# A change to a kernel

A Trainium2 kernel in raw Bass. Each change is traced through the code before it is run; then its result is given, and at the end why.

## The inputs

From the reference program:

~~~python
kernel_name = 'mk_seq_preln_d1_jaxref_r8_6383b8'
~~~

The reference program's inputs, by name, type and shape:

~~~text
L0_attn_x: float32 [8, 512, 128]
L0_attn_Wq: float32 [128, 128]
L0_attn_bq: float32 [128]
L0_attn_Wk: float32 [128, 128]
L0_attn_bk: float32 [128]
L0_attn_Wv: float32 [128, 128]
L0_attn_bv: float32 [128]
L0_attn_q_scale: float32 [8]
L0_attn_q_bias: float32 [8]
L0_attn_k_scale: float32 [8]
L0_attn_k_bias: float32 [8]
L0_attn_v_scale: float32 [8]
L0_attn_v_bias: float32 [8]
L0_attn_Wo: float32 [128, 128]
L0_attn_bo: float32 [128]
L0_ffn_w_gate: int32 [384, 128]
L0_ffn_w_up: int32 [384, 128]
L0_ffn_w_down: int32 [128, 384]
~~~

## The kernel

This version passes the check below. Parts that the changes do not touch are left out, as marked.

~~~python
import numpy as np
import concourse.bass as bass
from concourse import mybir
from contextlib import ExitStack
F32 = mybir.dt.float32
F16 = mybir.dt.float16
I32 = mybir.dt.int32
ALU = mybir.AluOpType
ACT = mybir.ActivationFunctionType
AX = mybir.AxisListType
B, S, D = 8, 512, 128
NH, HD = 16, 8
HID = 384
P = 128
NT = S // P
NF = HID // P
NG = 4
NU = NG * NT
STRIP = 32
HC = HD + 1
NO = 2
SLOTS = 4
SHIFT_SLOT = SLOTS - 1
SHIFT_UNITS = (2.0 ** 15, 2.0 ** 5, 1.0)
SHIFTS = len(SHIFT_UNITS)
LN_EPS, HEAD_EPS = 1e-5, 1e-6
W_SCALE = float(np.float32(1.0 / 127.0))
SCORE_BOUND = 60.0
RSQRT_SEED = float(0x5F3759DF)
EXPONENT = 0x7F800000
UNIT = float(1 << 23)
# ... lines 32 to 38 stand in the diff
        7: ["b_x2T"], 8: ["b_g0"], 9: ["b_u0"], 10: ["c_OT0", "b_g1"], 11: ["b_u1"],
# ... lines 40 to 53 stand in the diff
    def same_bank(p):
        return BANK[p] == BANK[piece]
# ... lines 56 to 72 left out
def wait_apart(eng, sem, value, passed):
    at_least(eng, sem, value)
    eng.sem_inc(passed, 1)
def build(nc, x_d, Wq_d, bq_d, Wk_d, bk_d, Wv_d, bv_d, qs_d, qb_d, ks_d, kb_d, vs_d, vb_d, Wo_d, bo_d,
          wg_d, wu_d, wd_d, parts_d, out_d):
    ctx = ExitStack()
    with ctx:
        def sb(name, shape, dt=F32):
            return ctx.enter_context(nc.sbuf_tensor(name, shape, dt))
        def ps(name, shape, dt=F32):
            return ctx.enter_context(nc.psum_tensor(name, shape, dt))
        def sem(name):
            return ctx.enter_context(nc.semaphore(name))
        ident = sb("ident", [P, P])
        wraw = sb("wraw", [P, 6, D])
        head_sum = sb("head_sum", [P, 6 * NH])
        wqkv = sb("wqkv", [P, 6, D])
        affine = sb("affine", [P, 6])
        q_aff = sb("q_aff", [P, 2])
# ... lines 92 to 96 left out
        wg_i = sb("wg_i", [P, NF, D], I32)
        wu_i = sb("wu_i", [P, NF, D], I32)
        wd_i = sb("wd_i", [P, NF, D], I32)
        wg_f = sb("wg_f", [P, NF, D])
        wu_f = sb("wu_f", [P, NF, D])
        wd_f = sb("wd_f", [P, NF, D])
# ... lines 103 to 105 left out
        neg_half = sb("neg_half", [P, NT])
        prm = sb("prm", [P, 4, HD])
# ... lines 108 to 113 stand in the diff
        expo_top = sb("expo_top", [P, 1])
        top_half = sb("top_half", [P, 1])
        joint_raw = sb("joint_raw", [P, 1], I32)
        joint = sb("joint", [P, 1], I32)
        unscale = sb("unscale", [P, 1], I32)
        aff2 = sb("aff2", [P, 4])
        aff_size = sb("aff_size", [P, 2])
        aff_expo = sb("aff_expo", [P, 2], I32)
        expo_gap = sb("expo_gap", [P, 1])
        joint_half = sb("joint_half", [P, 1])
        factor_raw = sb("factor_raw", [P, 1], I32)
        factors = sb("factors", [P, 2], I32)
        k_aff = sb("k_aff", [P, 2])
        shift_four = sb("shift_four", [P, NH // 2, HD])
        shift_pick = sb("shift_pick", [P, HD])
# ... lines 129 to 134 stand in the diff
        rs1 = sb("rs1", [P, NT])
        xn = sb("xn", [P, NT, D])
        xnT = sb("xnT", [P, S])
# ... lines 138 to 143 left out
        hv = sb("hv", [P, 3, NT, NH])
        hy = sb("hy", [P, 3, NT, NH])
# ... lines 146 to 148 left out
        parts = sb("parts", [P, 2, 2, S], F16)
        qst = sb("qst", [P, NG, S], F16)
        kst = sb("kst", [P, NG, S], F16)
        vaug = sb("vaug", [P, NT, NH, STRIP])
# ... lines 153 to 155 left out
        on = sb("on", [P, NT, D])
# ... lines 157 to 172 left out
        y = sb("y", [P, NT, D])
        scores = ps("scores", [P, 4, S])
# ... lines 175 to 182 stand in the diff
        parts_stored = sem("parts_stored")
        stackA_loaded = sem("stackA_loaded")
# ... lines 185 to 188 left out
        passed = sem("passed")
        filled = sem("filled")
# ... lines 191 to 196 stand in the diff
        bo2_done = sem("bo2_done")
        wT_filled = sem("wT_filled")
        wT_copied = sem("wT_copied")
        bound_step = sem("bound_step")
        flag_ready = sem("flag_ready")
        shift_step = sem("shift_step")
        shift_filled = sem("shift_filled")
        shift_stored = sem("shift_stored")
# ... lines 205 to 210 stand in the diff
        rs1_done = sem("rs1_done")
        xn_done = sem("xn_done")
        xT_filled = sem("xT_filled")
        xnT_done = sem("xnT_done")
# ... lines 215 to 223 left out
        hv_done = sem("hv_done")
        hv_v_done = sem("hv_v_done")
        seed_done = sem("seed_done")
        newton = sem("newton")
        rsqrt_done = sem("rsqrt_done")
# ... lines 229 to 231 left out
        part_done = sem("part_done")
# ... lines 233 to 269 left out
        read_out.update({f"g{j}": (ga_done, NF, j) for j in range(NF)})
        read_out.update({f"u{j}": (h_done, NF, j) for j in range(NF)})
# ... lines 272 to 278 stand in the diff
        x2Ts = [side[:, 2, :], oacc[:, :]]
        last_gates = [scores[:, j, :] for j in range(NF)]
        last_ups = [scores[:, 3, :], side[:, 0, :], side[:, 1, :]]
        last_downs = [oacc[:, 0:D], side[:, 2, 0:D], scores[:, 0, 0:D], scores[:, 1, 0:D]]
# ... lines 283 to 294 stand in the diff
                    wait_apart(sp, stackB_loaded, 16 * STACK_DMAS * b, passed)
                for part, places in enumerate(PLACES):
                    wait_apart(sp, part_done, 2 * b + part + 1, passed)
                    for which, slot, step, n in places:
                        src = parts[:, part:part + 1, which, :]
# ... lines 300 to 305 stand in the diff
                for which, stack in ((0, qst), (1, kst)):
                    src = parts_d[which].rearrange("(c q) r s -> (q r) c s", c=NG)
                    sp.dma_start(stack[:, 2 * half:2 * half + 2, :], src[:, 2 * half:2 * half + 2, :])\
                      .then_inc(loaded, 16)
            def load_res(b):
                wait_apart(sp, xbo_done, b, passed)
                sp.dma_start(x_res[:, :, :], x_t[b, :, :, :]).then_inc(xres_loaded, 16)
# ... lines 313 to 315 left out
            def shift_rows(i):
                sp.wait_ge(mx_part_done, SHIFTS * (i + 1))
# ... lines 318 to 321 left out
                sp.wait_ge(maxes_stored, 16 * NH * (i + 1))
                sp.dma_start(qst[:, :, :], parts_d[0].rearrange("(c q) r s -> (q r) c s", c=NG)).then_inc(shift_loaded, 16)
                sp.wait_ge(shift_loaded, 16 * (i + 1))
# ... lines 325 to 343 stand in the diff
            load_res(0)
# ... lines 345 to 353 stand in the diff
            def turn(i, phase):
                load_stack(i, 1, stackB_loaded)
# ... lines 356 to 378 left out
        def _(pool):
# ... lines 380 to 395 left out
            def residual(b):
                pool.wait_ge(xres_loaded, 16 * (b + 1))
                at_least(pool, x2_done, b)
                pool.tensor_tensor(out=x_bo[:, :, :], in0=x_res[:, :, :],
# ... lines 400 to 411 stand in the diff
                    .then_inc(shift_step, 1)
                pool.wait_ge(shift_step, 1)
# ... lines 414 to 426 left out
                pool.wait_ge(shift_step, 8)
                pool.tensor_tensor(out=shift_col[:, 0:1], in0=shift_col[:, 0:1], in1=shift_col[:, 2:3], op=ALU.add)\
# ... lines 429 to 437 stand in the diff
                if "a" in PHASES[phase]:
                    v_squares(i + 1)
                if "b" in PHASES[phase]:
# ... lines 441 to 446 stand in the diff
            turn(B - 2, "near")
            turn(B - 1, "last")
# ... lines 449 to 452 left out
        def _(act):
            for k, src in enumerate((Wq_d, Wk_d, Wv_d)):
# ... lines 455 to 464 stand in the diff
            def copy_o(b, o):
                act.wait_ge(pv_done, NU * b + NU // NO * (o + 1))
                at_least(act, OT_filled, NO * b + o)
                act.activation(osb[:, :], oacc[:, :], ACT.Copy).then_inc(osb_done, 1)
# ... lines 469 to 488 stand in the diff
                    kt = u % NT
                    at_least(act, pv_done, NU * i + u - NT + 1)
                    for c in range(2):
                        act.wait_ge(qk_done, 2 * NU * i + 2 * u + c + 1)
                        act.activation(probs[:, kt, 2 * c:2 * c + 2, :], scores[:, 2 * c:2 * c + 2, :], ACT.Exp,
                                       scale=unscale[:, 0:1].bitcast(F32)).then_inc(exp_done, 1)
                        if c == 0 and u == NU // NO + 1:
# ... lines 496 to 502 stand in the diff
                        tanh(i - 1, j, side[:, BANK[f"b_g{j}"], :])
            turn(0, "first")
# ... lines 505 to 509 left out
            act.wait_ge(pv_done, NU * B)
# ... lines 511 to 516 left out
        def _(pe):
            pe.wait_ge(filled, 3)
            for _ in range(WARM_UP):
                pe.matmul(scores[:, 3, 0:P], ident[:, :], ident[:, :], start=True, stop=True)
            def prepare_later_weights():
                for m, w in enumerate((wg_f, wu_f, wd_f)):
                    pe.wait_ge(ints_floated, m + 1)
# ... lines 524 to 530 stand in the diff
                    done, per_sequence, place = read_out[p[2:]]
                    at_least(pe, done, per_sequence * b + place + 1)
                return side[:, BANK[piece], :]
            def transposes(dst, src, tiles=range(NT)):
                for k, t in enumerate(tiles):
                    last = pe.transpose(dst[:, k * P:(k + 1) * P], src(t), ident[:, :])
                return last
            def strips(out, weights, moving, start=True, stop=True):
                for c in range(NG):
                    cols = slice(STRIP * c, STRIP * (c + 1))
# ... lines 541 to 607 left out
            def row_max_scores(i):
# ... lines 609 to 616 left out
                wait_apart(pe, mx_taken, NH * NT * (i + 1), passed)
                pe.transpose(scores[0:NH * NT, 0, 0:P], mx[:, :, :], ident[:, :]).then_inc(mxT_filled, 1)
                pe.wait_ge(shift_loaded, 16 * (i + 1))
# ... lines 620 to 642 stand in the diff
                        piece(name, i, [] if name in SECOND_HALVES else occupants_before(phase, i, name))
                    if u >= 1 or phase != "first":
# ... lines 645 to 683 left out
            for j in range(NF):
                pe.wait_ge(h_done, NF * (B - 1) + j + 1)
                for t in range(NT):
                    down = pe.matmul(last_downs[t], hT[:, j, t * P:(t + 1) * P], wdT[:, j, :],
                                     start=(j == 0), stop=(j == NF - 1))
                    if j == NF - 1:
# ... lines 690 to 709 stand in the diff
                dve.wait_ge(bo2_filled, 1)
                dve.tensor_tensor(out=bo2_row[:, :], in0=scores[:, 3, 0:D], in1=bo_row[:, :], op=ALU.add)\
                   .then_inc(bo2_done, 1)
            def score_bound():
                steps = [0]
                def link(ins):
                    steps[0] += 1
                    ins.then_inc(bound_step, 1)
                    dve.wait_ge(bound_step, steps[0])
                dve.wait_ge(prm_loaded, 64)
# ... lines 720 to 722 left out
                link(dve.scalar_tensor_tensor(out=bnd[:, 4:6], in0=bnd[:, 0:2], scalar=float(HD), in1=bnd[:, 2:4],
                                              op0=ALU.mult, op1=ALU.add))
# ... lines 725 to 757 stand in the diff
                    dve.bn_stats(stats[:, t, :], src[:, t, :]).then_inc(stats_done, 1)
                for t in tiles:
                    wait_apart(dve, stats_done, NT * b + t + 1, passed)
                    dve.bn_aggr(mv[:, t, :], stats[:, t, :]).then_inc(mv_done, 1)
            def norm_apply(b, src, dst, mv, rs, rs_done, done, half=None):
                tiles, n = (range(NT), 0) if half is None else (half_tiles[half], half)
                dve.wait_ge(rs_done, b + 1 + n)
# ... lines 765 to 774 stand in the diff
                   .then_inc(xnT_done, 1)
            def centred(b, w):
                name, sem_f = (("e_q", q_filled), ("e_k", k_filled))[w]
                dve.wait_ge(sem_f, b + 1)
                dve.tensor_tensor(out=qk_c[:, w, :, :],
                                  in0=side[:, BANK[name], :].rearrange("p (t d) -> p t d", t=NT),
                                  in1=wqkv[:, 3 + w, :].unsqueeze(1).broadcast_to((P, NT, D)), op=ALU.add)\
                   .then_inc(qkc_done, 1)
            def centred_v(b):
                dve.wait_ge(v_filled, b + 1)
                at_least(dve, vaugB_done, b)
                dve.tensor_tensor(out=v_c[:, :, :],
                                  in0=side[:, BANK["a_v"], :].rearrange("p (t d) -> p t d", t=NT),
                                  in1=wqkv[:, 5, :].unsqueeze(1).broadcast_to((P, NT, D)), op=ALU.add)\
                   .then_inc(vc_done, 1)
            def sums_v(b):
                dve.wait_ge(vsq_done, b + 1)
                dve.reduce_sum(v_sum[:, :], v_sq[:, :, :].rearrange("p t (h d) -> p (t h) d", d=HD), AX.X)\
                   .then_inc(vsum_done, 1)
                dve.wait_ge(vsum_done, b + 1)
                dve.tensor_scalar(hv[:, 2, :, :].rearrange("p t h -> p (t h)"), v_sum[:, :], 1.0 / HD, HEAD_EPS,
                                  ALU.mult, ALU.add).then_inc(hv_v_done, 1)
            def sums_qk(b):
                dve.wait_ge(qksq_done, 2 * (b + 1))
                dve.reduce_sum(qk_sum[:, :], qk_sq[:, :, :, :].rearrange("p w t (h d) -> p (w t h) d", d=HD), AX.X)\
                   .then_inc(qksum_done, 1)
# ... lines 801 to 832 stand in the diff
                                      in1=hy[:, w, :, :].rearrange("p t h -> p (t h)").unsqueeze(2)
                                      .broadcast_to((P, NT * NH, HD)), op=ALU.mult).then_inc(qkn_done, 1)
            def affined(b, w):
                name = ("a_rq", "a_rk")[w]
                dve.wait_ge(r_filled, 2 * b + w + 1)
                sc, bi = ((q_aff[:, 0:1], q_aff[:, 1:2]), (k_aff[:, 0:1], k_aff[:, 1:2]))[w]
                dve.tensor_scalar(qk_f[:, w, :], side[:, BANK[name], :], sc, bi, ALU.mult, ALU.add).then_inc(qkf_done, 1)
            def first_part(b):
                at_least(dve, parts_stored, 16 * PART_DMAS * b)
                dve.wait_ge(qkf_done, 2 * (b + 1))
                dve.tensor_copy(parts[:, 0, :, :], qk_f[:, :, :]).then_inc(part_done, 1)
            def second_part(b):
                dve.wait_ge(part_done, 2 * b + 1)
                dve.tensor_tensor(out=parts[:, 1, :, :], in0=qk_f[:, :, :], in1=parts[:, 0, :, :], op=ALU.subtract)\
                   .then_inc(part_done, 1)
# ... lines 848 to 854 stand in the diff
                    last = dve.tensor_tensor(out=vaug[:, :, hs, HC * k:HC * k + HD], in0=v,
                                             in1=hy[:, 2, :, hs].unsqueeze(3).broadcast_to((P, NT, NG, HD)),
                                             op=ALU.mult)
                last.then_inc(vaugA_done if half == 0 else vaugB_done, 1)
            def divide(b, half):
# ... lines 860 to 909 left out
            def row_maxima(i):
# ... lines 911 to 920 left out
                dve.scalar_tensor_tensor(out=mx_rest[:, :], in0=mx_parts[:, 0, :], scalar=-SHIFT_UNITS[0], in1=top,
                                         op0=ALU.mult, op1=ALU.add).then_inc(mx_rest_done, 1)
# ... lines 923 to 925 left out
                dve.wait_ge(mx_part_done, n + 2)
# ... lines 927 to 969 stand in the diff
                    fill_v(i, 1)
# ... lines 971 to 997 left out
                if behind:
# ... lines 999 to 1013 stand in the diff
                    silu_up(i - 1, 2)
# ... lines 1015 to 1080 left out
    parts = nc.dram_tensor("parts_dram", (2, P, SLOTS, S), F16, kind="Internal").ap()
# ... lines 1082 to 1085 left out
~~~

## The check

Each version is built for the chip and then run in the instruction-level simulator with its race detector on. The run must end, and the outputs must be finite and agree with the reference within bounds. A version can fail by a data race, a semaphore race, a deadlock, NaN or inf, wrong values, a read of memory that it has not written, or a refusal by the build. The simulator fills memory that was never written with NaN and refuses most reads of bytes that still belong to an earlier tile. The race detector takes semaphore waits and drains, with what follows from them, as order. Queue order serves between TensorE's matmuls and transposes, except in the row-tile case below; on another engine it does not order a compute instruction's write after an earlier compute instruction's read, whatever the distance. It also counts as data races, when nothing orders them, two engines on one PSUM bank and 32-partition quadrant, reads included; two matmuls from different row tiles of one tiling mode into one bank and quadrant; and two Pool instructions in which different Q7 cores both read or both write the same 16 partitions, the cores being counted from each operand's start partition. A wait on an engine's compute instruction covers its earlier compute instructions. Most reads of SBUF or PSUM bytes last written under another tensor's name are refused, padding included.

## Change 1, to the kernel above

~~~diff
--- before.py
+++ after.py
@@ -32,7 +32,7 @@
 BIAS = 127
 TOP = 12
 PLACES = [[(0, 0, 1, 2), (1, 0, 2, 2)], [(0, 2, 1, 1), (1, 1, 1, 1)]]
-WARM_UP = 10
+WARM_UP = 18
 STACK_DMAS = 2
 PART_DMAS = sum(len(p) for p in PLACES)
 SIDE = {0: ["a_v"], 1: ["a_rq"], 2: ["b_OT1", "a_rk"], 3: ["b_onT", "e_xT"], 4: ["b_Wo"], 5: ["e_q"], 6: ["e_k"],
@@ -40,14 +40,18 @@
         12: ["b_g2"], 13: ["b_u2"], 14: ["b_d0"], 15: ["b_d1"]}
 BANK = {"a_v": 1, "a_rq": 2, "b_OT1": 0, "a_rk": 1, "b_onT": 2, "e_xT": 0, "b_Wo": 1, "e_q": 2, "e_k": 0, "b_x2T": 1,
         "b_g0": 2, "b_u0": 0, "c_OT0": 2, "b_g1": 1, "b_u1": 0, "b_g2": 1, "b_u2": 2, "b_d0": 0}
+FIRST_SIDE = {1: ["f_xT"], 2: ["f_q"], 3: ["f_k"], 4: ["a_v"], 6: ["e_xT"], 8: ["a_rq"], 9: ["a_rk", "e_q"], 10: ["e_k"],
+              11: ["c_OT0"]}
+BANK.update({"f_xT": 0, "f_q": 2, "f_k": 0})
 SECOND_HALVES = {"b_d1": "b_d0"}
-SIDE_ORDER = [p for u in range(NU) for p in SIDE.get(u, []) if p not in SECOND_HALVES]
-PHASES = {"first": "ace", "loop": "abce", "near": "abc", "last": "bc"}
-TURNS_AHEAD = {"e": 2, "a": 1, "c": 0, "b": -1}
-PROLOGUE = [("e_xT", -2), ("a_v", -1), ("e_q", -2), ("e_k", -2), ("a_rq", -1), ("a_rk", -1),
-            ("e_xT", -1), ("e_q", -1), ("e_k", -1)]
+PHASES = {"first": "face", "loop": "abce", "near": "abc", "last": "bc"}
+TURNS_AHEAD = {"e": 2, "f": 1, "a": 1, "c": 0, "b": -1}
+PROLOGUE = [("e_xT", -2), ("e_q", -2), ("e_k", -2), ("a_v", -1), ("a_rq", -1), ("a_rk", -1)]
+def slots_of(phase):
+    return FIRST_SIDE if phase == "first" else SIDE
 def pieces_of(phase):
-    return [p for p in SIDE_ORDER if p[0] in PHASES[phase]]
+    return [p for u in range(NU) for p in slots_of(phase).get(u, [])
+            if p[0] in PHASES[phase] and p not in SECOND_HALVES]
 def sequence_of(piece, i):
     return i + TURNS_AHEAD[piece[0]]
 def occupants_before(phase, i, piece):
@@ -108,6 +112,7 @@
         prm2 = sb("prm2", [P, 4, HD])
         bnd = sb("bnd", [P, 8])
         flag = sb("flag", [P, 1], I32)
+        prm_sq = sb("prm_sq", [P, 4, HD])
         size = sb("size", [P, 2, HD])
         expo = sb("expo", [P, 2, HD], I32)
         expo_sum = sb("expo_sum", [P, HD])
@@ -129,6 +134,7 @@
         shift_col = sb("shift_col", [P, 3])
         shift_fill = sb("shift_fill", [P, 2, S], F16)
         x_in = sb("x_in", [P, NT, D])
+        x_in1 = sb("x_in1", [P, NT, D])
         stats1 = sb("stats1", [P, NT, 6])
         mv1 = sb("mv1", [P, NT, 2])
         ve1 = sb("ve1", [P, NT])
@@ -175,8 +181,11 @@
         oacc = ps("oacc", [P, S])
         side = ps("side", [P, 3, S])
         w_loaded = sem("w_loaded")
+        b_loaded = sem("b_loaded")
+        group_loaded = sem("group_loaded")
         prm_loaded = sem("prm_loaded")
         wi_loaded = sem("wi_loaded")
+        qk_aff_loaded = sem("qk_aff_loaded")
         aux_loaded = sem("aux_loaded")
         x_loaded = sem("x_loaded")
         xres_loaded = sem("xres_loaded")
@@ -191,6 +200,7 @@
         consts = sem("consts")
         head_sums_done = sem("head_sums_done")
         w_centred = sem("w_centred")
+        squares_own = sem("squares_own")
         small_done = sem("small_done")
         ints_floated = sem("ints_floated")
         bo2_filled = sem("bo2_filled")
@@ -205,6 +215,7 @@
         shift_cleared = sem("shift_cleared")
         size_step = sem("size_step")
         unscale_done = sem("unscale_done")
+        qk_aff_done = sem("qk_aff_done")
         stats1_done = sem("stats1_done")
         mv1_done = sem("mv1_done")
         ve1_done = sem("ve1_done")
@@ -272,7 +283,7 @@
         x_t = x_d.rearrange("b (p t) d -> b p t d", t=NT)
         out_t = out_d.rearrange("b (p t) d -> b p t d", t=NT)
         head_vec = [qs_d, qb_d, ks_d, kb_d, vs_d, vb_d]
-        N_W, N_AUX = 3 + 3, 6 + 2
+        N_W, N_QK_AFF, N_AUX = 3, 4, 2 + 2
         OTs = [side[:, 1, :], side[:, 0, :]]
         onTs = [scores[:, 1, :], scores[:, 2, :]]
         Wos = [scores[:, 0, :], scores[:, 3, :]]
@@ -283,12 +294,25 @@
         HALF_TILES = NT // 2
         half_cols = [slice(0, S // 2), slice(S // 2, S)]
         half_tiles = [range(0, HALF_TILES), range(HALF_TILES, NT)]
+        def store_own_parts(eng, which):
+            for part, places in enumerate(PLACES):
+                eng.wait_ge(part_done, part + 1)
+                for w, slot, step, n in places:
+                    if w == which:
+                        src = parts[:, part:part + 1, which, :]
+                        eng.dma_start(parts_d[which, :, slot:slot + step * (n - 1) + 1:step, :],
+                                      src if n == 1 else src.broadcast_to((P, n, S))).then_inc(parts_stored, 16)
+        def load_first_groups(eng, which, stack):
+            eng.wait_ge(parts_stored, 16 * PART_DMAS)
+            src = parts_d[which].rearrange("(c q) r s -> (q r) c s", c=NG)
+            for g, loaded in ((0, group_loaded), (1, stackA_loaded)):
+                eng.dma_start(stack[:, g, :], src[:, g, :]).then_inc(loaded, 16)
         block = ctx.enter_context(nc.Block())
         @block.sync
         def _(sp):
             def load_x(b):
                 if not (isinstance(b, int) and b == 0):
-                    wait_apart(sp, xn_done, NT * b, passed)
+                    wait_apart(sp, xn_done, NT * (1 if isinstance(b, int) and b == 2 else b), passed)
                 sp.dma_start(x_in[:, :, :], x_t[b, :, :, :]).then_inc(x_loaded, 16)
             def store_parts(b):
                 if not (isinstance(b, int) and b == 0):
@@ -300,6 +324,8 @@
                         sp.dma_start(parts_d[which, :, slot:slot + step * (n - 1) + 1:step, :],
                                      src if n == 1 else src.broadcast_to((P, n, S))).then_inc(parts_stored, 16)
             def load_stack(b, half, loaded):
+                if isinstance(b, int) and b == 0:
+                    assert half == 1
                 wait_apart(sp, parts_stored, 16 * PART_DMAS * (b + 1), passed)
                 if not (isinstance(b, int) and b == 0):
                     wait_apart(sp, qk_done, 2 * NU * b - (NU if half == 0 else 0), passed)
@@ -325,19 +351,22 @@
                 sp.dma_start(parts_d[0, :, SHIFT_SLOT, :], shift_fill[:, 0, :]).then_inc(shift_cleared, 16)
                 wait_apart(sp, shift_cleared, 16 * (i + 1), passed)
             load_x(0)
-            sp.wait_ge(w_loaded, 16 * N_W)
+            for k, src in enumerate(head_vec[:4]):
+                sp.dma_start(prm[:, k, :], src.rearrange("(a n) -> a n", a=1).broadcast_to((P, HD)))\
+                  .then_inc(prm_loaded, 16)
+            def load_affine(k, loaded):
+                sp.dma_start(affine[:, k:k + 1],
+                             head_vec[k].rearrange("(a d b) -> a d b", a=1, b=1).broadcast_to((NH, HD, 1)))\
+                  .then_inc(loaded, 16)
+            for k in range(4):
+                load_affine(k, qk_aff_loaded)
+            sp.dma_start(x_in1[:, :, :], x_t[1, :, :, :]).then_inc(x_loaded, 16)
             for dst, src in ((wg_i, wg_d.rearrange("(j p) d -> p j d", p=P)),
                              (wu_i, wu_d.rearrange("(j p) d -> p j d", p=P)),
                              (wd_i, wd_d.rearrange("p (j h) -> p j h", j=NF))):
                 sp.dma_start(dst[:, :, :], src).then_inc(wi_loaded, 16)
-            load_x(1)
-            for k, src in enumerate(head_vec[:4]):
-                sp.dma_start(prm[:, k, :], src.rearrange("(a n) -> a n", a=1).broadcast_to((P, HD)))\
-                  .then_inc(prm_loaded, 16)
-            for k, src in enumerate(head_vec):
-                sp.dma_start(affine[:, k:k + 1],
-                             src.rearrange("(a d b) -> a d b", a=1, b=1).broadcast_to((NH, HD, 1)))\
-                  .then_inc(aux_loaded, 16)
+            for k in range(4, 6):
+                load_affine(k, aux_loaded)
             sp.dma_start(wo_raw[:, :], Wo_d).then_inc(aux_loaded, 16)
             sp.dma_start(bo_row[:, :], bo_d.rearrange("(a n) -> a n", a=1).broadcast_to((P, D)))\
               .then_inc(aux_loaded, 16)
@@ -345,9 +374,9 @@
             sp.wait_ge(shift_filled, 2)
             for which in range(2):
                 sp.dma_start(parts_d[which, :, SHIFT_SLOT, :], shift_fill[:, which, :]).then_inc(shift_stored, 16)
-            store_parts(0)
+            store_own_parts(sp, 0)
             sp.wait_ge(shift_stored, 32)
-            load_stack(0, 0, stackA_loaded)
+            load_first_groups(sp, 0, qst)
             load_x(2)
             sp.wait_ge(flag_ready, 1)
             needs_max = sp.value_load(flag[0:1, 0:1], min_val=0, max_val=1)
@@ -400,12 +429,43 @@
                                    in1=bo2_row[:, :].unsqueeze(1).broadcast_to((P, NT, D)), op=ALU.add)\
                     .then_inc(xbo_done, 1)
             norm_power(0, mv1, ve1, rs1, mv1_done, ve1_done, rs1_done)
-            pool.memset(vaug[:, :, :, :], 0.0).then_inc(filled, 1)
-            pool.wait_ge(filled, 4)
-            for k in range(2):
-                ones = vaug[:, :, :, HC * k + HD].rearrange("p t (o k j) -> p k (t o) j", k=2, j=NG)[:, k, :, :]
-                pool.memset(ones, 1.0).then_inc(consts, 1)
             pool.memset(shift_fill[:, 0, :], 0.0).then_inc(shift_filled, 1)
+            def factors_of_scores():
+                steps = [0]
+                def link(ins):
+                    steps[0] += 1
+                    ins.then_inc(size_step, 1)
+                    pool.wait_ge(size_step, steps[0])
+                pool.wait_ge(prm_loaded, 64)
+                link(pool.tensor_tensor(out=prm_sq[:, :, :], in0=prm[:, :, :], in1=prm[:, :, :], op=ALU.mult))
+                link(pool.tensor_tensor(out=size[:, :, :], in0=prm_sq[:, 0:4:2, :], in1=prm_sq[:, 1:4:2, :], op=ALU.add))
+                link(pool.tensor_scalar(expo[:, :, :], size[:, :, :].bitcast(I32), EXPONENT, None, ALU.bitwise_and))
+                link(pool.tensor_tensor(out=expo_sum[:, :], in0=expo[:, 0, :], in1=expo[:, 1, :], op=ALU.add))
+                n = HD // 2
+                while n:
+                    out = expo_sum[:, 0:n] if n > 1 else expo_top[:, :]
+                    link(pool.tensor_tensor(out=out, in0=expo_sum[:, 0:n], in1=expo_sum[:, n:2 * n], op=ALU.max))
+                    n //= 2
+                link(pool.tensor_scalar(top_half[:, :], expo_top[:, :], 102 * UNIT, -0.5, ALU.max, ALU.mult))
+                link(pool.tensor_scalar(joint_raw[:, :], top_half[:, :], (2 * TOP + 2 * BIAS) * UNIT, None, ALU.add))
+                link(pool.tensor_scalar(joint[:, :], joint_raw[:, :], EXPONENT, None, ALU.bitwise_and))
+                pool.tensor_scalar(unscale[:, :], joint[:, :], -1.0, 2 * BIAS * UNIT, ALU.mult, ALU.add)\
+                    .then_inc(unscale_done, 1)
+                pool.wait_ge(qk_aff_loaded, 16 * N_QK_AFF)
+                link(pool.tensor_tensor(out=aff2[:, :], in0=affine[:, 0:4], in1=affine[:, 0:4], op=ALU.mult))
+                link(pool.tensor_tensor(out=aff_size[:, :], in0=aff2[:, 0:4:2], in1=aff2[:, 1:4:2], op=ALU.add))
+                link(pool.tensor_scalar(aff_expo[:, :], aff_size[:, :].bitcast(I32), EXPONENT, None, ALU.bitwise_and))
+                link(pool.tensor_tensor(out=expo_gap[:, :], in0=aff_expo[:, 1:2], in1=aff_expo[:, 0:1], op=ALU.subtract))
+                link(pool.tensor_scalar(expo_gap[:, :], expo_gap[:, :], 0.25, 0.5 * BIAS * UNIT, ALU.mult, ALU.add))
+                link(pool.tensor_scalar(joint_half[:, :], joint[:, :], 0.5, None, ALU.mult))
+                link(pool.tensor_tensor(out=factor_raw[:, :], in0=expo_gap[:, :], in1=joint_half[:, :], op=ALU.add))
+                link(pool.tensor_scalar(factors[:, 0:1], factor_raw[:, :], EXPONENT, None, ALU.bitwise_and))
+                link(pool.tensor_scalar(factor_raw[:, :], joint[:, :], BIAS * UNIT, None, ALU.add))
+                link(pool.tensor_tensor(out=factors[:, 1:2], in0=factor_raw[:, :], in1=factors[:, 0:1], op=ALU.subtract))
+                pool.tensor_scalar(q_aff[:, :], affine[:, 0:2], factors[:, 0:1].bitcast(F32), HD ** -0.5,
+                                   ALU.mult, ALU.mult).then_inc(qk_aff_done, 1)
+                pool.tensor_scalar(k_aff[:, :], affine[:, 2:4], factors[:, 1:2].bitcast(F32), None, ALU.mult)\
+                    .then_inc(qk_aff_done, 1)
             def shift_units():
                 rows = ident[:, :].rearrange("p (h d) -> p h d", d=HD)
                 pool.tensor_tensor(out=shift_four[:, :, :], in0=rows[:, 0:8, :], in1=rows[:, 8:16, :], op=ALU.add)\
@@ -429,9 +489,15 @@
                     .then_inc(shift_step, 1)
                 pool.wait_ge(shift_step, 9)
                 pool.tensor_copy(shift_fill[:, 1, :], shift_col[:, 0:1].broadcast_to((P, S))).then_inc(shift_filled, 1)
+            factors_of_scores()
             shift_units()
+            pool.wait_ge(xn_done, NT)
+            pool.memset(vaug[:, :, :, :], 0.0).then_inc(filled, 1)
+            pool.wait_ge(filled, 4)
+            for k in range(2):
+                ones = vaug[:, :, :, HC * k + HD].rearrange("p t (o k j) -> p k (t o) j", k=2, j=NG)[:, k, :, :]
+                pool.memset(ones, 1.0).then_inc(consts, 1)
             norm_power(1, mv1, ve1, rs1, mv1_done, ve1_done, rs1_done)
-            pool.wait_ge(bo2_done, 1)
             def turn(i, phase):
                 if "e" in PHASES[phase]:
                     norm_power(i + 2, mv1, ve1, rs1, mv1_done, ve1_done, rs1_done)
@@ -441,6 +507,7 @@
                     residual(i - 1)
                     norm_power(i - 1, mv2, ve2, rs2, mv2_done, ve2_done, rs2_done)
             turn(0, "first")
+            pool.wait_ge(bo2_done, 1)
             turn(1, "loop")
             with pool.Fori(2, B - 2) as i:
                 turn(i, "loop")
@@ -455,10 +522,11 @@
                 act.dma_start(wraw[:, k, :], src).then_inc(w_loaded, 16)
             for k, src in enumerate((bq_d, bk_d, bv_d)):
                 act.dma_start(wraw[:, 3 + k, :], src.rearrange("(a n) -> a n", a=1).broadcast_to((P, D)))\
-                   .then_inc(w_loaded, 16)
-            act.wait_ge(wi_loaded, 48)
-            for dst, src, factor in ((wg_f, wg_i, W_SCALE), (wu_f, wu_i, W_SCALE), (wd_f, wd_i, W_SCALE / 2)):
-                act.activation(dst[:, :, :], src[:, :, :], ACT.Copy, scale=factor).then_inc(ints_floated, 1)
+                   .then_inc(b_loaded, 16)
+            def floats():
+                act.wait_ge(wi_loaded, 48)
+                for dst, src, factor in ((wg_f, wg_i, W_SCALE), (wu_f, wu_i, W_SCALE), (wd_f, wd_i, W_SCALE / 2)):
+                    act.activation(dst[:, :, :], src[:, :, :], ACT.Copy, scale=factor).then_inc(ints_floated, 1)
             def tanh(b, j, gate):
                 act.wait_ge(g_filled, NF * b + j + 1)
                 act.activation(th[:, j, :], gate, ACT.Tanh, scale=0.5).then_inc(tanh_done, 1)
@@ -469,20 +537,21 @@
             def square(b, w):
                 act.wait_ge(qkc_done, 2 * b + w + 1)
                 act.activation(qk_sq[:, w, :, :], qk_c[:, w, :, :], ACT.Square).then_inc(qksq_done, 1)
+            square(0, 0)
+            square(0, 1)
             act.wait_ge(vc_done, 1)
             act.activation(v_sq[:, :, :], v_c[:, :, :], ACT.Square).then_inc(vsq_done, 1)
-            square(0, 0)
-            square(0, 1)
+            floats()
             for m, wT in enumerate((wgT, wuT, wdT)):
                 act.wait_ge(wT_filled, m + 1)
                 act.activation(wT[:, :, :], scores[:, m, 0:NF * P].rearrange("p (j d) -> p j d", j=NF), ACT.Copy)\
                    .then_inc(wT_copied, 1)
-            act.wait_ge(xT_filled, 2)
-            act.activation(xnT[:, :], side[:, BANK["e_xT"], :], ACT.Copy).then_inc(xnT_done, 1)
-            square(1, 0)
-            square(1, 1)
+            store_own_parts(act, 1)
+            act.wait_ge(shift_stored, 32)
+            load_first_groups(act, 1, kst)
             act.wait_ge(unscale_done, 1)
             SQUARES_AT = {6: 0, 7: 1}
+            FIRST_SQUARES_AT = {3: (1, 0), 4: (1, 1), 10: (2, 0), 11: (2, 1)}
             TANH_AT = {8: 0, 10: 1, 12: 2}
             def turn(i, phase):
                 for u in range(NU):
@@ -496,7 +565,9 @@
                             copy_o(i, 0)
                     if u == 0 and "b" in PHASES[phase]:
                         copy_o(i - 1, 1)
-                    if "e" in PHASES[phase] and u in SQUARES_AT:
+                    if phase == "first" and u in FIRST_SQUARES_AT:
+                        square(*FIRST_SQUARES_AT[u])
+                    if phase == "loop" and u in SQUARES_AT:
                         square(i + 2, SQUARES_AT[u])
                     if "b" in PHASES[phase] and u in TANH_AT:
                         j = TANH_AT[u]
@@ -524,7 +595,7 @@
                     for j in range(NF):
                         last = pe.transpose(scores[:, m, j * P:(j + 1) * P], w[:, j, :], ident[:, :])
                     last.then_inc(wT_filled, 1)
-                pe.wait_ge(small_done, 4)
+                pe.wait_ge(small_done, 2)
                 pe.matmul(scores[:, 3, 0:D], vb_rep[:, :], wo_raw[:, :], start=True, stop=True).then_inc(bo2_filled, 1)
             def bank_free(occupants, piece):
                 for p, b in occupants:
@@ -620,23 +691,29 @@
             for k, (name, turn_before) in enumerate(PROLOGUE):
                 if k == 1:
                     pe.wait_ge(w_centred, 1)
-                if name == "a_rq":
-                    prepare_later_weights()
                 piece(name, turn_before, occupant_in_prologue(k))
+            prepare_later_weights()
             pe.wait_ge(wT_copied, 3)
             pe.wait_ge(bo2_done, 1)
             pe.wait_ge(flag_ready, 1)
             needs_max = pe.value_load(flag[0:1, 0:1], min_val=0, max_val=1)
             def turn(i, phase):
-                pe.wait_ge(stackA_loaded, 16 * STACK_DMAS * (i + 1))
+                if phase == "first":
+                    pe.wait_ge(group_loaded, 32)
+                else:
+                    pe.wait_ge(stackA_loaded, 16 * STACK_DMAS * (i + 1))
                 with pe.If(needs_max > 0):
+                    if phase == "first":
+                        pe.wait_ge(stackA_loaded, 16 * STACK_DMAS)
                     pe.wait_ge(stackB_loaded, 16 * STACK_DMAS * (i + 1))
                     at_least(pe, exp_done, 2 * NU * i)
                     row_max_scores(i)
                 for u in range(NU):
+                    if phase == "first" and u == NT:
+                        pe.wait_ge(stackA_loaded, 16 * STACK_DMAS)
                     if u == NU // 2:
                         pe.wait_ge(stackB_loaded, 16 * STACK_DMAS * (i + 1))
-                    todo = [p for p in SIDE[u] if p[0] in PHASES[phase]]
+                    todo = [p for p in slots_of(phase).get(u, []) if p[0] in PHASES[phase]]
                     scores_of(i, u, 0)
                     scores_of(i, u, 1)
                     for name in todo:
@@ -690,20 +767,21 @@
                         down.then_inc(d_filled, 1)
         @block.vector
         def _(dve):
+            def centre(rows, loaded, n, k):
+                dve.wait_ge(loaded, 16 * n)
+                heads = wraw[:, rows, :].rearrange("p k (h d) -> p (k h) d", d=HD)
+                sums = head_sum[:, 3 * NH * k:3 * NH * (k + 1)]
+                dve.reduce_sum(sums, heads, AX.X).then_inc(head_sums_done, 1)
+                dve.wait_ge(head_sums_done, k + 1)
+                dve.scalar_tensor_tensor(out=wqkv[:, rows, :].rearrange("p k (h d) -> p (k h) d", d=HD),
+                                         in0=sums.unsqueeze(2).broadcast_to((P, 3 * NH, HD)),
+                                         scalar=-1.0 / HD, in1=heads, op0=ALU.mult, op1=ALU.add).then_inc(w_centred, 1)
             def centre_weights():
-                dve.wait_ge(w_loaded, 16 * N_W)
-                heads = wraw[:, :, :].rearrange("p k (h d) -> p (k h) d", d=HD)
-                dve.reduce_sum(head_sum[:, :], heads, AX.X).then_inc(head_sums_done, 1)
-                dve.wait_ge(head_sums_done, 1)
-                dve.scalar_tensor_tensor(out=wqkv[:, :, :].rearrange("p k (h d) -> p (k h) d", d=HD),
-                                         in0=head_sum[:, :].unsqueeze(2).broadcast_to((P, 6 * NH, HD)),
-                                         scalar=-1.0 / HD, in1=heads, op0=ALU.mult, op1=ALU.add).then_inc(w_centred, 1)
+                centre(slice(0, 3), w_loaded, N_W, 0)
+            def centre_biases():
+                centre(slice(3, 6), b_loaded, 3, 1)
             def prepare_small():
                 dve.wait_ge(aux_loaded, 16 * N_AUX)
-                dve.tensor_scalar(q_aff[:, :], affine[:, 0:2], factors[:, 0:1].bitcast(F32), HD ** -0.5,
-                                  ALU.mult, ALU.mult).then_inc(small_done, 1)
-                dve.tensor_scalar(k_aff[:, :], affine[:, 2:4], factors[:, 1:2].bitcast(F32), None, ALU.mult)\
-                   .then_inc(small_done, 1)
                 dve.tensor_copy(vb_rep[:, :], affine[:, 5:6].broadcast_to((P, P))).then_inc(small_done, 1)
                 dve.tensor_scalar(wo[:, :], wo_raw[:, :], affine[:, 4:5], None, ALU.mult).then_inc(small_done, 1)
             def output_bias():
@@ -725,33 +803,6 @@
                 link(dve.tensor_tensor(out=bnd[:, 6:7], in0=bnd[:, 4:5], in1=bnd[:, 5:6], op=ALU.mult))
                 link(dve.tensor_scalar(bnd[:, 7:8], bnd[:, 6:7], SCORE_BOUND ** 2 * HD / 4, -1.0, ALU.is_le, ALU.mult))
                 dve.tensor_scalar(flag[:, :], bnd[:, 7:8], 1.0, None, ALU.add).then_inc(flag_ready, 1)
-            def score_factors():
-                steps = [0]
-                def link(ins):
-                    steps[0] += 1
-                    ins.then_inc(size_step, 1)
-                    dve.wait_ge(size_step, steps[0])
-                dve.wait_ge(bound_step, 1)
-                link(dve.tensor_tensor(out=size[:, :, :], in0=prm2[:, 0:4:2, :], in1=prm2[:, 1:4:2, :], op=ALU.add))
-                link(dve.tensor_scalar(expo[:, :, :], size[:, :, :].bitcast(I32), EXPONENT, None, ALU.bitwise_and))
-                link(dve.tensor_tensor(out=expo_sum[:, :], in0=expo[:, 0, :], in1=expo[:, 1, :], op=ALU.add))
-                link(dve.reduce_max(expo_top[:, :], expo_sum[:, :], AX.X))
-                link(dve.tensor_scalar(top_half[:, :], expo_top[:, :], 102 * UNIT, -0.5, ALU.max, ALU.mult))
-                link(dve.tensor_scalar(joint_raw[:, :], top_half[:, :], (2 * TOP + 2 * BIAS) * UNIT, None, ALU.add))
-                link(dve.tensor_scalar(joint[:, :], joint_raw[:, :], EXPONENT, None, ALU.bitwise_and))
-                dve.tensor_scalar(unscale[:, :], joint[:, :], -1.0, 2 * BIAS * UNIT, ALU.mult, ALU.add)\
-                   .then_inc(unscale_done, 1)
-                dve.wait_ge(aux_loaded, 16 * N_AUX)
-                link(dve.tensor_tensor(out=aff2[:, :], in0=affine[:, 0:4], in1=affine[:, 0:4], op=ALU.mult))
-                link(dve.tensor_tensor(out=aff_size[:, :], in0=aff2[:, 0:4:2], in1=aff2[:, 1:4:2], op=ALU.add))
-                link(dve.tensor_scalar(aff_expo[:, :], aff_size[:, :].bitcast(I32), EXPONENT, None, ALU.bitwise_and))
-                link(dve.tensor_tensor(out=expo_gap[:, :], in0=aff_expo[:, 1:2], in1=aff_expo[:, 0:1], op=ALU.subtract))
-                link(dve.tensor_scalar(joint_half[:, :], joint[:, :], 0.5, 0.5 * BIAS * UNIT, ALU.mult, ALU.add))
-                link(dve.scalar_tensor_tensor(out=factor_raw[:, :], in0=expo_gap[:, :], scalar=0.25,
-                                              in1=joint_half[:, :], op0=ALU.mult, op1=ALU.add))
-                link(dve.tensor_scalar(factors[:, 0:1], factor_raw[:, :], EXPONENT, None, ALU.bitwise_and))
-                link(dve.scalar_tensor_tensor(out=factors[:, 1:2], in0=joint[:, :], scalar=BIAS * UNIT,
-                                              in1=factors[:, 0:1], op0=ALU.add, op1=ALU.subtract))
             def norm_stats(b, src, stats, mv, src_ready, stats_done, mv_done, tiles=range(NT)):
                 src_ready()
                 for t in tiles:
@@ -765,10 +816,12 @@
                 for t in tiles:
                     dve.tensor_scalar(dst[:, t, :], src[:, t, :], mv[:, t, 0:1], rs[:, t:t + 1],
                                       ALU.subtract, ALU.mult).then_inc(done, 1)
+            def x_source(b):
+                return x_in1 if isinstance(b, int) and b == 1 else x_in
             def ln1_stats(b):
-                norm_stats(b, x_in, stats1, mv1, lambda: dve.wait_ge(x_loaded, 16 * (b + 1)), stats1_done, mv1_done)
+                norm_stats(b, x_source(b), stats1, mv1, lambda: dve.wait_ge(x_loaded, 16 * (b + 1)), stats1_done, mv1_done)
             def ln1_apply(b):
-                norm_apply(b, x_in, xn, mv1, rs1, rs1_done, xn_done)
+                norm_apply(b, x_source(b), xn, mv1, rs1, rs1_done, xn_done)
             def copy_xT(b):
                 dve.wait_ge(xT_filled, b + 1)
                 dve.tensor_copy(xnT[:, :], side[:, BANK["e_xT"], :])\
@@ -801,32 +854,31 @@
                 dve.wait_ge(qksum_done, b + 1)
                 dve.tensor_scalar(hv[:, 0:2, :, :].rearrange("p w t h -> p (w t h)"), qk_sum[:, :], 1.0 / HD, HEAD_EPS,
                                   ALU.mult, ALU.add).then_inc(hv_done, 1)
-            def variances(b, v_ready, with_qk=True):
-                if with_qk:
-                    dve.wait_ge(hv_done, b + 1)
-                dve.wait_ge(hv_v_done, v_ready)
-                dve.tensor_scalar(hy[:, :, :, :].bitcast(I32), hv[:, :, :, :].bitcast(I32), -0.5, RSQRT_SEED,
-                                  ALU.mult, ALU.add).then_inc(seed_done, 1)
-                dve.wait_ge(seed_done, b + 1)
-                newton_step(b, 0)
+            n_qk = 2 * NT * NH
             v_all, y_all, t_all = (z[:, :, :, :].rearrange("p w t h -> p (w t h)") for z in (hv, hy, ht))
-            def newton_step(b, k):
+            RUN_OF_QK, RUN_OF_V = slice(0, n_qk), slice(n_qk, n_qk + NT * NH)
+            def newton_step(run, k, cols):
                 def step(ins, n):
                     ins.then_inc(newton, 1)
-                    dve.wait_ge(newton, 8 * b + 3 * k + n)
-                step(dve.tensor_tensor(out=t_all, in0=y_all, in1=y_all, op=ALU.mult), 1)
-                step(dve.scalar_tensor_tensor(out=t_all, in0=t_all, scalar=-0.5, in1=v_all,
-                                              op0=ALU.mult, op1=ALU.mult), 2)
+                    dve.wait_ge(newton, 8 * run + 3 * k + n)
+                v, y, t = v_all[:, cols], y_all[:, cols], t_all[:, cols]
+                step(dve.tensor_tensor(out=t, in0=y, in1=y, op=ALU.mult), 1)
+                step(dve.scalar_tensor_tensor(out=t, in0=t, scalar=-0.5, in1=v, op0=ALU.mult, op1=ALU.mult), 2)
+                last = dve.scalar_tensor_tensor(out=y, in0=t, scalar=1.5, in1=y, op0=ALU.add, op1=ALU.mult)
                 if k < 2:
-                    step(dve.scalar_tensor_tensor(out=y_all, in0=t_all, scalar=1.5, in1=y_all,
-                                                  op0=ALU.add, op1=ALU.mult), 3)
-            def rsqrt_end(b):
-                newton_step(b, 1)
-                newton_step(b, 2)
-                dve.scalar_tensor_tensor(out=y_all, in0=t_all, scalar=1.5, in1=y_all, op0=ALU.add, op1=ALU.mult)\
-                   .then_inc(rsqrt_done, 1)
+                    step(last, 3)
+                else:
+                    last.then_inc(rsqrt_done, 1)
+            def rsqrt_begin(run, cols=slice(0, n_qk + NT * NH)):
+                dve.tensor_scalar(y_all[:, cols].bitcast(I32), v_all[:, cols].bitcast(I32), -0.5, RSQRT_SEED,
+                                  ALU.mult, ALU.add).then_inc(seed_done, 1)
+                dve.wait_ge(seed_done, run + 1)
+                newton_step(run, 0, cols)
+            def rsqrt_end(run, cols=slice(0, n_qk + NT * NH)):
+                newton_step(run, 1, cols)
+                newton_step(run, 2, cols)
             def heads_normed(b):
-                dve.wait_ge(rsqrt_done, b + 1)
+                dve.wait_ge(rsqrt_done, 1 if isinstance(b, int) and b == 0 else b + 2)
                 for w in range(2):
                     dve.tensor_tensor(out=qk_n[:, w, :, :].rearrange("p t (h d) -> p (t h) d", d=HD),
                                       in0=qk_c[:, w, :, :].rearrange("p t (h d) -> p (t h) d", d=HD),
@@ -848,7 +900,7 @@
             def fill_v(b, half):
                 at_least(dve, pv_done, NU * b - (NU // 2 if half == 0 else 0))
                 if half == 0:
-                    dve.wait_ge(rsqrt_done, 1 if isinstance(b, int) and b == 0 else b + 2)
+                    dve.wait_ge(rsqrt_done, 2 if isinstance(b, int) and b == 0 else b + 3)
                 for k in range(2):
                     hs = slice(NG * (2 * half + k), NG * (2 * half + k + 1))
                     v = v_c[:, :, :].rearrange("p t (h d) -> p t h d", d=HD)[:, :, hs, :]
@@ -927,43 +979,71 @@
                 dve.scalar_tensor_tensor(out=mx_parts[:, 2, :], in0=mx_parts[:, 1, :], scalar=-SHIFT_UNITS[1],
                                          in1=mx_rest[:, :], op0=ALU.mult, op1=ALU.add).then_inc(mx_part_done, 1)
             ln1_stats(0)
+            centre_weights()
             ln1_apply(0)
-            centre_weights()
             copy_xT(0)
-            ln1_stats(1)
-            centred_v(0)
+            centre_biases()
+            dve.wait_ge(w_centred, 2)
             centred(0, 0)
             centred(0, 1)
-            score_bound()
-            score_factors()
-            sums_v(0)
+            centred_v(0)
             sums_qk(0)
-            variances(0, 1)
-            prepare_small()
-            rsqrt_end(0)
+            dve.wait_ge(hv_done, 1)
+            rsqrt_begin(0, RUN_OF_QK)
+            rsqrt_end(0, RUN_OF_QK)
             heads_normed(0)
-            ln1_apply(1)
-            dve.wait_ge(small_done, 4)
+            dve.wait_ge(qk_aff_done, 2)
             affined(0, 0)
             affined(0, 1)
             first_part(0)
             second_part(0)
-            output_bias()
+            score_bound()
+            ln1_stats(1)
+            prepare_small()
+            sums_v(0)
+            dve.wait_ge(hv_v_done, 1)
+            rsqrt_begin(1, RUN_OF_V)
+            rsqrt_end(1, RUN_OF_V)
             dve.wait_ge(consts, 2)
             fill_v(0, 0)
-            centred(1, 0)
-            centred(1, 1)
+            output_bias()
+            ln1_apply(1)
             fill_v(0, 1)
-            sums_qk(1)
-            variances(1, 1)
-            rsqrt_end(1)
-            heads_normed(1)
             dve.wait_ge(flag_ready, 1)
             needs_max = dve.value_load(flag[0:1, 0:1], min_val=0, max_val=1)
             def turn(i, phase):
                 early, ahead, behind = (k in PHASES[phase] for k in "eab")
                 with dve.If(needs_max > 0):
                     row_maxima(i)
+                if phase == "first":
+                    copy_xT(1)
+                    ln1_stats(2)
+                    centred(1, 0)
+                    centred(1, 1)
+                    ln1_apply(2)
+                    centred_v(1)
+                    sums_qk(1)
+                    dve.wait_ge(hv_done, 2)
+                    rsqrt_begin(2)
+                    rsqrt_end(2)
+                    heads_normed(1)
+                    copy_xT(2)
+                    affined(1, 0)
+                    affined(1, 1)
+                    first_part(1)
+                    centred(2, 0)
+                    second_part(1)
+                    centred(2, 1)
+                    sums_v(1)
+                    divide(0, 0)
+                    sums_qk(2)
+                    dve.wait_ge(hv_done, 3)
+                    dve.wait_ge(hv_v_done, 2)
+                    rsqrt_begin(3)
+                    rsqrt_end(3)
+                    heads_normed(2)
+                    fill_v(1, 0)
+                    return
                 if early:
                     ln1_stats(i + 2)
                 if phase != "first":
@@ -999,15 +1079,18 @@
                     copy_x2T(i - 1)
                 if early:
                     sums_qk(i + 2)
+                if early:
+                    dve.wait_ge(hv_done, i + 3)
                 if ahead:
-                    variances(i + 2, i + 2, early)
+                    dve.wait_ge(hv_v_done, i + 2)
+                    rsqrt_begin(i + 3)
                 if behind:
                     silu_up(i - 1, 0)
                 divide(i, 0)
                 if behind:
                     silu_up(i - 1, 1)
                 if ahead:
-                    rsqrt_end(i + 2)
+                    rsqrt_end(i + 3)
                 if early:
                     heads_normed(i + 2)
                 if behind:
~~~

### Trace

1. Hunks in order.
   - Schedule: `WARM_UP` 18; `FIRST_SIDE`, `f_` pieces on side banks 0, 2, 0; shorter `PROLOGUE`.
   - Buffers: `prm_sq`, `x_in1` (2 KiB per partition).
   - Semaphores: `b_loaded`, `group_loaded`, `qk_aff_loaded`, `squares_own`, `qk_aff_done`; `N_W` 3, `N_QK_AFF` 4, `N_AUX` 4.
   - SP: `store_own_parts`, `load_first_groups`, `load_x(2)` gate changed, `x_in1` load issued early, `w_loaded` wait removed.
   - Pool: score factors moved here from DVE; `vaug` memset later; `bo2_done` wait moved.
   - ACT: `b_loaded`, `floats()`, squares order, own parts of `which=1`.
   - PE: later weights after the prologue; first turn waits on `group_loaded`, then `stackA_loaded`.
   - DVE: `centre` in two halves, rsqrt runs over column ranges, new first turn.

2. rsqrt runs. Each run makes 3+3+2 = 8 `newton` increments, so `8 * run + 3 * k + n` starts at 0, 8, 16, 24. Run 0 is Q/K of sequence 0, run 1 is V of 0, run 2 is all columns (Q/K of 1), run 3 is all columns (Q/K of 2, V of 1). `heads_normed(0)` waits 1, `heads_normed(1)` 3, `heads_normed(2)` 4. `fill_v(0,0)` waits 2 and `fill_v(1,0)` 4. Loop turn 1 runs number 4 and waits 5; turn 6 runs number 9. All counts agree.

3. Does run 2 overwrite `hy` while `fill_v(0,1)` still reads it? `centred_v(1)` comes first with `at_least(dve, vaugB_done, b)`, b = 1, and that wait covers the earlier DVE reads. Run 3 comes after `dve.wait_ge(hv_done, 3)`, which covers `heads_normed(1)`. Closed.

4. `xn` and `xnT`. `ln1_apply(1)` follows `copy_xT(0)`, which waited for the transposes; `ln1_apply(2)` follows `copy_xT(1)`. `copy_xT(2)` follows `centred(1,0)`, `centred(1,1)` and `centred_v(1)`, which waited for all three PE readers of `xnT`. `qk_c` is rewritten by `centred(2,0)` only after `sums_qk(1)` and `affined(1,*)`. These hold.

5. Side banks in the first turn. `f_xT` takes bank 0 after `e_k`; its data need `ln1_apply(1)`, later on DVE than `centred(0,1)`. `f_q` takes bank 2 after `a_rq`, read by `affined(0,0)` before `copy_xT(1)`. `e_xT` takes bank 0 after `f_k`, and `ln1_apply(2)` follows `centred(1,1)`. The body of `occupants_before` is left out, but these data dependences alone order the accesses. For turn 1, `a_v` on bank 1 follows `stackA_loaded` at 64, which needs `second_part(1)`, after `affined(1,1)`.

6. Parts and groups. SP and ACT each store two pieces, so `parts_stored` ends at 64 = 16 × 4. Each engine raises `group_loaded` and `stackA_loaded` by 16, giving 32 each, and both are waited for at 32. Complete totals, so no ambiguity. `w_loaded` (48), `b_loaded` (48), `qk_aff_loaded` (64) and `aux_loaded` (64) are likewise waited for at their full totals.

7. `x_loaded`, one semaphore for the three loads before the turns. SP issues `load_x(0)`, then small DMAs, then `sp.dma_start(x_in1[:, :, :], x_t[1, :, :, :]).then_inc(x_loaded, 16)`. Can the second load increment before the first has landed? Between the two stand only `dma_start` calls; SP has no wait there. Before the change `load_x(1)` stood behind `wait_apart(sp, xn_done, NT * b, passed)`, which with b = 1 meant that sequence 0 had been loaded and normalised. That gate went with the move to `x_in1`.

8. DVE begins with `ln1_stats(0)`: `dve.wait_ge(x_loaded, 16 * (b + 1))`, that is 16. Up to 32 may be posted by the two DMAs in flight. The Trainium skill's DMA page says that completion is not FIFO per issuing engine, and that two DMAs in flight on one semaphore can fill each other's count, so each in-flight slot needs its own. Being on one SP queue does not close it. The wait at 16 can be met by increments of the `x_in1` load, and `bn_stats` would then read `x_in` not fully landed.

9. Does the third load repeat it? `load_x(2)` waits for `xn_done` at 4, which comes from sequence 0 only. SP's other waits there are `part_done`, `parts_stored` and `shift_stored`, and DVE reaches `ln1_stats(1)` after `second_part(0)`.

10. Pool factors. Is `prm_sq` written before use? Yes: `link` waits after each step. `size_step` is Pool's alone. The max tree halves 8 to 4, 2, 1, and its last output is `expo_top`. With n = 4 and n = 2 the output equals in0 element for element, which is harmless.

11. `factor_raw` is I32. With scales near 1, `expo_top` is about 254 units, so `joint` is 278 − 127 = 151 units of 2^23. `pool.tensor_scalar(factor_raw[:, :], joint[:, :], BIAS * UNIT, None, ALU.add)` then gives 278 units, above 256 units = 2^31. The removed DVE code kept this sum inside one `scalar_tensor_tensor` and stored only 278 − 139 = 139. The new store leaves the int32 range. If the conversion saturates, `factors[:, 1:2]` is about 117 units, k shrinks by about 2^22 and the scores flatten. The Trainium skill does not say what an out-of-range conversion gives; a wrapping path could cancel. This is a second probable fault, showing only in the values.

12. Deadlock? ACT's `square(1,0)` at u = 3 needs `f_q` from PE's u = 2, and `square(2,*)` at 10 and 11 needs `e_q`, `e_k` at 9 and 10. DVE's `divide(0,0)` precedes `sums_qk(2)` and needs `c_OT0` at PE u = 11, which does not wait on those sums. Pool's `vaug` memset waits only for `xn_done` 4. No cycle shows.

13. Weighing: the `x_loaded` ambiguity is structural, met at DVE's first wait, and independent of input values. The int32 overflow would appear later as finite wrong values. The forecast is a semaphore race on `x_loaded`, with wrong values as the alternative.

Verdict before the run: it fails with a semaphore race (chance of passing: 9 in 100).

### Result

The version was refused by the build.

~~~text
AssertionError: tensor_scalar on nc.gpsimd: op0=bitwise_and and op1=bypass must each be one of bypass, add, subtract, mult, max, min, is_equal, is_gt, is_ge, is_le, is_lt, the Pool engine's TENSOR_SCALAR op set (neuron-cc: NCC_IXCG966 "Instruction engine check failed (Pool)"; a bit-vector op pair is a Vector-engine-only form there, NCC_IBIR766). not_equal and the bit-vector ops run on nc.vector.tensor_scalar; divide, pow, mod and abs_max on neither engine's tensor_scalar
  line 1166, in kernel: build(nc, *args, parts, out)
  line 407, in build: @block.gpsimd
  line 492, in _: factors_of_scores()
  line 442, in factors_of_scores: link(pool.tensor_scalar(expo[:, :, :], size[:, :, :].bitcast(I32), EXPONENT, None, ALU.bitwise_and))
~~~

## Why change 1 failed

Another version passed the same check. Against the failing version (the hunks that bear on the fault; 3 others are left out):

~~~diff
--- before.py
+++ after.py
@@ -27,7 +27,6 @@
 W_SCALE = float(np.float32(1.0 / 127.0))
 SCORE_BOUND = 60.0
 RSQRT_SEED = float(0x5F3759DF)
-EXPONENT = 0x7F800000
 UNIT = float(1 << 23)
 BIAS = 127
 TOP = 12
@@ -114,19 +113,19 @@
         flag = sb("flag", [P, 1], I32)
         prm_sq = sb("prm_sq", [P, 4, HD])
         size = sb("size", [P, 2, HD])
-        expo = sb("expo", [P, 2, HD], I32)
+        expo = sb("expo", [P, 2, HD])
         expo_sum = sb("expo_sum", [P, HD])
-        expo_top = sb("expo_top", [P, 1])
-        top_half = sb("top_half", [P, 1])
-        joint_raw = sb("joint_raw", [P, 1], I32)
+        expo_top = sb("expo_top", [P, 4])
         joint = sb("joint", [P, 1], I32)
         unscale = sb("unscale", [P, 1], I32)
         aff2 = sb("aff2", [P, 4])
         aff_size = sb("aff_size", [P, 2])
-        aff_expo = sb("aff_expo", [P, 2], I32)
+        aff_expo = sb("aff_expo", [P, 2])
         expo_gap = sb("expo_gap", [P, 1])
         joint_half = sb("joint_half", [P, 1])
-        factor_raw = sb("factor_raw", [P, 1], I32)
+        expo_fit = sb("expo_fit", [P, 1])
+        q_expo = sb("q_expo", [P, 1], I32)
+        k_expo = sb("k_expo", [P, 3])
         factors = sb("factors", [P, 2], I32)
         k_aff = sb("k_aff", [P, 2])
         shift_four = sb("shift_four", [P, NH // 2, HD])
@@ -439,29 +439,30 @@
                 pool.wait_ge(prm_loaded, 64)
                 link(pool.tensor_tensor(out=prm_sq[:, :, :], in0=prm[:, :, :], in1=prm[:, :, :], op=ALU.mult))
                 link(pool.tensor_tensor(out=size[:, :, :], in0=prm_sq[:, 0:4:2, :], in1=prm_sq[:, 1:4:2, :], op=ALU.add))
-                link(pool.tensor_scalar(expo[:, :, :], size[:, :, :].bitcast(I32), EXPONENT, None, ALU.bitwise_and))
+                link(pool.tensor_scalar(expo[:, :, :], size[:, :, :].bitcast(I32), 1.0 / UNIT, None, ALU.mult))
                 link(pool.tensor_tensor(out=expo_sum[:, :], in0=expo[:, 0, :], in1=expo[:, 1, :], op=ALU.add))
-                n = HD // 2
-                while n:
-                    out = expo_sum[:, 0:n] if n > 1 else expo_top[:, :]
-                    link(pool.tensor_tensor(out=out, in0=expo_sum[:, 0:n], in1=expo_sum[:, n:2 * n], op=ALU.max))
-                    n //= 2
-                link(pool.tensor_scalar(top_half[:, :], expo_top[:, :], 102 * UNIT, -0.5, ALU.max, ALU.mult))
-                link(pool.tensor_scalar(joint_raw[:, :], top_half[:, :], (2 * TOP + 2 * BIAS) * UNIT, None, ALU.add))
-                link(pool.tensor_scalar(joint[:, :], joint_raw[:, :], EXPONENT, None, ALU.bitwise_and))
-                pool.tensor_scalar(unscale[:, :], joint[:, :], -1.0, 2 * BIAS * UNIT, ALU.mult, ALU.add)\
+                one = [expo_sum[:, d:d + 1] for d in range(HD)]
+                link(pool.tensor_scalar(expo_top[:, 0:1], one[0], one[1], one[2], ALU.max, ALU.max))
+                link(pool.tensor_scalar(expo_top[:, 1:2], expo_top[:, 0:1], one[3], one[4], ALU.max, ALU.max))
+                link(pool.tensor_scalar(expo_top[:, 2:3], expo_top[:, 1:2], one[5], one[6], ALU.max, ALU.max))
+                link(pool.tensor_scalar(expo_top[:, 3:4], expo_top[:, 2:3], one[7], 102.0, ALU.max, ALU.max))
+                link(pool.tensor_scalar(joint[:, :], expo_top[:, 3:4], -0.5, float(2 * TOP + 2 * BIAS),
+                                        ALU.mult, ALU.add))
+                pool.tensor_scalar(unscale[:, :], joint[:, :], -UNIT, 2 * BIAS * UNIT, ALU.mult, ALU.add)\
                     .then_inc(unscale_done, 1)
                 pool.wait_ge(qk_aff_loaded, 16 * N_QK_AFF)
                 link(pool.tensor_tensor(out=aff2[:, :], in0=affine[:, 0:4], in1=affine[:, 0:4], op=ALU.mult))
                 link(pool.tensor_tensor(out=aff_size[:, :], in0=aff2[:, 0:4:2], in1=aff2[:, 1:4:2], op=ALU.add))
-                link(pool.tensor_scalar(aff_expo[:, :], aff_size[:, :].bitcast(I32), EXPONENT, None, ALU.bitwise_and))
+                link(pool.tensor_scalar(aff_expo[:, :], aff_size[:, :].bitcast(I32), 0.25 / UNIT, None, ALU.mult))
                 link(pool.tensor_tensor(out=expo_gap[:, :], in0=aff_expo[:, 1:2], in1=aff_expo[:, 0:1], op=ALU.subtract))
-                link(pool.tensor_scalar(expo_gap[:, :], expo_gap[:, :], 0.25, 0.5 * BIAS * UNIT, ALU.mult, ALU.add))
-                link(pool.tensor_scalar(joint_half[:, :], joint[:, :], 0.5, None, ALU.mult))
-                link(pool.tensor_tensor(out=factor_raw[:, :], in0=expo_gap[:, :], in1=joint_half[:, :], op=ALU.add))
-                link(pool.tensor_scalar(factors[:, 0:1], factor_raw[:, :], EXPONENT, None, ALU.bitwise_and))
-                link(pool.tensor_scalar(factor_raw[:, :], joint[:, :], BIAS * UNIT, None, ALU.add))
-                link(pool.tensor_tensor(out=factors[:, 1:2], in0=factor_raw[:, :], in1=factors[:, 0:1], op=ALU.subtract))
+                link(pool.tensor_scalar(joint_half[:, :], joint[:, :], 0.5, 0.5 * BIAS, ALU.mult, ALU.add))
+                link(pool.tensor_tensor(out=expo_fit[:, :], in0=expo_gap[:, :], in1=joint_half[:, :], op=ALU.add))
+                link(pool.tensor_scalar(q_expo[:, :], expo_fit[:, :], 1.0, None, ALU.mult))
+                link(pool.tensor_scalar(factors[:, 0:1], q_expo[:, :], UNIT, None, ALU.mult))
+                link(pool.tensor_scalar(k_expo[:, 0:1], q_expo[:, :], -1.0, float(BIAS), ALU.mult, ALU.add))
+                link(pool.tensor_scalar(k_expo[:, 1:2], joint[:, :], 1.0, None, ALU.mult))
+                link(pool.tensor_tensor(out=k_expo[:, 2:3], in0=k_expo[:, 0:1], in1=k_expo[:, 1:2], op=ALU.add))
+                link(pool.tensor_scalar(factors[:, 1:2], k_expo[:, 2:3], UNIT, None, ALU.mult))
                 pool.tensor_scalar(q_aff[:, :], affine[:, 0:2], factors[:, 0:1].bitcast(F32), HD ** -0.5,
                                    ALU.mult, ALU.mult).then_inc(qk_aff_done, 1)
                 pool.tensor_scalar(k_aff[:, :], affine[:, 2:4], factors[:, 1:2].bitcast(F32), None, ALU.mult)\
~~~

The change moves the score factors from `score_factors` on `dve` to `factors_of_scores` on `pool` and carries the exponent mask with them. The build stops at the first masked instruction: `link(pool.tensor_scalar(expo[:, :, :], size[:, :, :].bitcast(I32), EXPONENT, None, ALU.bitwise_and))`. The message states the deciding rule: Pool's TENSOR_SCALAR takes bypass, add, subtract, mult, max, min and the listed comparisons, and bit-vector ops belong on `nc.vector.tensor_scalar`. The skill pages give no such op list.

Three more Pool lines use the mask, writing `joint`, `aff_expo` and `factors[:, 0:1]`; they would be refused too (not run). In the kernel before the change the same masks stood on `dve`, where the form is allowed.

The repair deletes `EXPONENT` and all four masks. Exponents are read as numbers, by multiplying the integer view by `1.0 / UNIT` or `0.25 / UNIT`. They become whole at the I32 tiles `joint` and `q_expo`, and multiplying by `UNIT` turns them back into bit patterns. Every scalar op left there is mult, add or max. That cures the refusal: the forbidden op is gone and a power-of-two factor is still formed.

On a chip. The build refuses this version, so no program exists and nothing reaches a chip.

The trace in hindsight. Step 10 went wrong. It asked "Is `prm_sq` written before use?", checked `link`, `size_step` and the max tree, and never set the four `ALU.bitwise_and` lines against what Pool can execute. The move from `dve.` to `pool.` was printed in both halves of the diff, so the op of each moved line could have been tested. Legality on the new engine was assumed.

Steps 7 and 8 name a different weakness, two loads in flight on `x_loaded`. The build never got that far (not run), and the printed hunks of the passing version do not touch `x_loaded`. Step 9's list of SP waits omits the printed `sp.wait_ge(shift_filled, 2)`. Step 5 claims too much when it says that data dependences alone order the side banks: `e_q` takes bank 2 after `a_rq`, and its data come from `copy_xT(2)`, which stands before `affined(1, 0)`, the reader of `a_rq`, on DVE. That pair rests on the wait in `bank_free`.

Step 11's arithmetic recounts correctly: 151 + 127 = 278 units, above 256. Its effect is not run; the passing version has no such integer store, because `k_expo` is F32 and subtracts before adding `joint`, giving about 139. Step 13 therefore ranked run-time faults above a refusal that is met first.

To carry over. When instructions move from VectorE to Pool, check each one's ALU op against Pool's op set before tracing order or values: here `bitwise_and` in `tensor_scalar` is accepted on Vector and refused on Pool.
